# A change to a kernel

A Trainium2 kernel in Tile for eight cores. Each change is traced through the code before it is run; then its result is given, and at the end why.

## The inputs

From the reference program:

~~~python
kernel_name = 'mk_seq_preln_d1_jaxref_r8_daf3a8'
~~~

The reference program's inputs, by name, type and shape, before any split over the cores:

~~~text
L0_attn_x: bfloat16 [1, 2048, 256]
L0_attn_global_tokens: bfloat16 [1, 16, 256]
L0_attn_ln_scale: bfloat16 [256]
L0_attn_ln_bias: bfloat16 [256]
L0_attn_Wq: bfloat16 [256, 256]
L0_attn_Wk: bfloat16 [256, 256]
L0_attn_Wv: bfloat16 [256, 256]
L0_attn_Wo: bfloat16 [256, 256]
L0_ffn_gate_w: bfloat16 [64, 256]
L0_ffn_w_gate: bfloat16 [64, 176, 256]
L0_ffn_w_up: bfloat16 [64, 176, 256]
L0_ffn_w_down: bfloat16 [64, 256, 176]
L0_ffn_sh_gate: bfloat16 [352, 256]
L0_ffn_sh_up: bfloat16 [352, 256]
L0_ffn_sh_down: bfloat16 [256, 352]
~~~

## The kernel

This version passes the check below. Parts that the changes do not touch are left out, as marked.

~~~python
import contextlib
import numpy as np
import ml_dtypes
import concourse.bass as bass
from concourse import mybir
from concourse.kernels.custom_comms.mesh import (
    tile_mesh_allgather_device,
    tile_mesh_alltoall_device,
)
BF = mybir.dt.bfloat16
F32 = mybir.dt.float32
ALU = mybir.AluOpType
ACT = mybir.ActivationFunctionType
AX = mybir.AxisListType
GROUPS = [list(range(8))]
D = 256
NEG = -30000.0
CAP = 32
EXPERT_CAP = 384.0
EPS = 1e-5
PAY = 320
def input_shard_spec():
    return {}
def _constants():
    p = np.arange(128)
    ident = np.eye(128, dtype=np.float32)
# ... lines 27 to 35 left out
    before = np.stack([np.broadcast_to((np.arange(8) < c)[None, :], (128, 8)) for c in range(8)])
    percore = np.concatenate([np.stack([first] + [mask] * 7), before], 2).reshape(8 * 128, 120).astype(ml_dtypes.bfloat16)
    return shared, percore
def kernel(tc, ins, outs):
# ... lines 40 to 45 left out
    with contextlib.ExitStack() as st:
        sb = st.enter_context(tc.sbuf_pool(name="sb", bufs=1))
        wk = st.enter_context(tc.sbuf_pool(name="wk", bufs=2))
        pp = st.enter_context(tc.psum_pool(name="pp", bufs=1))
        def mm_tile(name):
            return pp.tile([128, 512], F32, name=name, tag="mm", bufs=7)
        def tr_tile(name):
            return pp.tile([128, 1024], BF, name=name, tag="tr", bufs=1)
        flip = [0]
        def evac(out_ap, in_ap, eng=None):
            if eng is None:
                flip[0] ^= 1
                eng = "v" if flip[0] else "s"
            if eng == "v":
                nc.vector.tensor_copy(out_ap, in_ap)
            else:
                nc.scalar.copy(out_ap, in_ap)
        nc.scalar.preload_act_table_set("natural_log_exp_and_others")
        pid_a = nc.scalar.partition_id()
        xo = sb.tile([128, 2, D], BF, name="xo")
        xh = sb.tile([48, D], BF, name="xh")
        pcore = sb.tile([128, 120], BF, name="pcore")
        consts = sb.tile([128, 624], BF, name="consts")
        nc.scalar.dma_start(out=consts[:, 0:240], in_=cs_dram[:, 0:240])
        nc.scalar.dma_start(out=xo[:], in_=x[0, bass.ds(pid_a * 256, 256), :].rearrange("(t p) d -> p t d", p=128))
        nc.scalar.dma_start(out=xh[0:32], in_=x[0, bass.ds((pid_a * 256 + 2016) % 2048, 32), :])
        nc.scalar.dma_start(out=pcore[:], in_=cp_dram[bass.ds(pid_a * 128, 128), :])
        nc.gpsimd.dma_start(out=xh[32:48], in_=ins["L0_attn_global_tokens"][0, :, :])
        lnp = sb.tile([128, 2, 2], BF, name="lnp")
# ... lines 75 to 77 left out
        before = pcore[:, 112:120]
        ident = consts[:, 0:128]
# ... lines 80 to 82 left out
        def load_T(name, ap, cols=2):
            t = sb.tile([128, cols, ap.shape[0]], BF, name=name)
            nc.sync.dma_start_transpose(t[:], ap)
            return t
        wkc = load_T("wkc", ins["L0_attn_Wk"][:, :])
        wqc = load_T("wqc", ins["L0_attn_Wq"][:, :])
        wvT = load_T("wvT", ins["L0_attn_Wv"][:, :])
        woT = load_T("woT", ins["L0_attn_Wo"][:, :])
        pid = nc.sync.partition_id()
        wgT = load_T("wgT", ins["L0_ffn_w_gate"][:, :, :].rearrange("e f d -> (e f) d")[bass.ds(pid * 1408, 1408), :])
        wuT = load_T("wuT", ins["L0_ffn_w_up"][:, :, :].rearrange("e f d -> (e f) d")[bass.ds(pid * 1408, 1408), :])
        wd_rows = ins["L0_ffn_w_down"][:, :, :].rearrange("e d f -> (e d) f")
        wdA_ = load_T("wdA", wd_rows[bass.ds(pid * 2048, 2048), 0:128], 1)
        wdC_ = load_T("wdC", wd_rows[bass.ds(pid * 2048, 2048), 48:176], 1)
# ... lines 97 to 102 left out
        gw_raw = sb.tile([64, D], BF, name="gw_raw")
# ... lines 104 to 106 left out
        ones = sb.tile([128, 512], BF, name="ones")
        nc.vector.memset(ones[:], 1.0)
        epst = sb.tile([128, 2], F32, name="epst")
        nc.vector.memset(epst[:, 0:1], EPS)
        nc.vector.memset(epst[:, 1:2], EPS * EPS)
        mvx = sb.tile([128, 3, 2], F32, name="mvx")
        nc.vector.memset(mvx[:], 1.0)
        wqT = sb.tile([128, 2, 16, 32], BF, name="wqT")
        wkT = sb.tile([128, 2, 16, 32], BF, name="wkT")
        nc.vector.memset(wkT[:], 0.0)
        nc.vector.memset(wqT[:], 0.0)
        minus = sb.tile([128, 1], F32, name="minus")
        mxp = [sb.tile([128, 4, 4, 32], BF, name=f"mxp{t}") for t in range(2)]
        v_aug = [sb.tile([112, 2, 16, 17], BF, name=f"vaug{t}") for t in range(2)]
        lg = [sb.tile([128, 72], F32, name=f"lg{t}") for t in range(2)]
        m8 = [sb.tile([128, 10], F32, name=f"m8{t}") for t in range(2)]
        lns = sb.tile([128, 2, 2], F32, name="lns")
        nc.gpsimd.tensor_copy(lns[:], lnp[:])
        for t in range(2):
            nc.gpsimd.memset(mxp[t][:], 0.0)
            nc.gpsimd.memset(v_aug[t][:, :, :, 16:17], 1.0)
            nc.gpsimd.memset(lg[t][:, 64:72], -1e30)
            nc.gpsimd.memset(m8[t][:, 0:2], -1e30)
        identf = sb.tile([128, 128], F32, name="identf")
        nc.gpsimd.tensor_copy(identf[:], ident)
        def moments(mv_ap, src, n, tag):
            bs = wk.tile([128, 6], F32, name="bs", tag="bs" + tag)
            nc.vector.bn_stats(out=bs[:n], in_=src)
            nc.vector.bn_aggr(out=mv_ap, in_=bs[:n])
        def rstd(out_ap, var_ap, n, tag, double=False):
            l = wk.tile([128, 3], F32, name="lnv", tag="lnv" + tag)
            w = var_ap.shape[1]
            b = epst[:n, 1:2] if double else epst[:n, 0:1]
            nc.scalar.activation(l[:n, 0:w], var_ap, ACT.Ln, bias=b, scale=1.0 + EPS if double else 1.0)
            nc.scalar.activation(out_ap, l[:n, 0:w], ACT.Exp, scale=-0.5)
        xn = sb.tile([128, 2, D], BF, name="xn")
        xnh = sb.tile([48, D], BF, name="xnh")
        r12 = sb.tile([128, 3], F32, name="r12")
        xnb = sb.tile([128, 2, 4, 112], BF, name="xnb")
        def norm(t):
            nc.vector.tensor_scalar(out=xn[:, t, :], in0=xo[:, t, :], scalar1=mvx[:, t, 0:1], scalar2=r12[:, t : t + 1], op0=ALU.subtract, op1=ALU.mult)
        moments(mvx[:, 0, :], xo[:, 0, :], 128, "x0")
        moments(mvx[:, 1, :], xo[:, 1, :], 128, "x1")
        moments(mvx[0:32, 2, :], xh[0:32], 32, "xh")
        rstd(r12[:], mvx[:, :, 1], 128, "x0", True)
        norm(0)
        nc.vector.tensor_scalar(out=xnh[0:32], in0=xh[0:32], scalar1=mvx[0:32, 2, 0:1], scalar2=r12[0:32, 2:3], op0=ALU.subtract, op1=ALU.mult)
        nc.gpsimd.tensor_copy(xnh[32:48], xh[32:48])
        cmp_ = lambda w: w[:].rearrange("p k (h e) -> p k h e", h=16)
        nc.scalar.copy(wkT[:, :, :, 0:16], cmp_(wkc))
        nc.vector.tensor_scalar(out=wqT[:, :, :, 0:16], in0=cmp_(wqc), scalar1=0.25, scalar2=None, op0=ALU.mult)
        norm(1)
        def ln_v(out_ap, in_ap, k):
            nc.vector.tensor_scalar(out=out_ap, in0=in_ap, scalar1=lns[:, 0, k : k + 1], scalar2=lns[:, 1, k : k + 1], op0=ALU.mult, op1=ALU.add)
        def ln_s(out_ap, in_ap, k):
            nc.scalar.activation(out_ap, in_ap, ACT.Identity, bias=lns[:, 1, k : k + 1], scale=lns[:, 0, k : k + 1])
        def x_transposes(t):
            pst = tr_tile(f"xtr{t}")
            for k in range(2):
                nc.tensor.transpose(pst[:, k * 128 : (k + 1) * 128], xn[:, t, k * 128 : (k + 1) * 128], ident)
            if t == 0:
                for k in range(2):
                    nc.tensor.transpose(pst[:, 256 + k * 48 : 256 + (k + 1) * 48], xnh[:, k * 128 : (k + 1) * 128], ident[0:48, 0:48])
            for k in range(2):
                src = pst[:, k * 128 : (k + 1) * 128]
                f = ln_v if k == 0 else ln_s
                f(xnb[:, k, 2 * t : 2 * t + 2, 32:96], src.rearrange("p (b n) -> p b n", b=2), k)
                nh = 2 if t == 0 else 1
                f(xnb[:, k, 2 * t + 1 : 2 * t + 1 + nh, 0:32], src.rearrange("p (b n) -> p b n", b=2)[:, 0:nh, 32:64], k)
                if t == 0:
                    f(xnb[:, k, 0, 0:32], pst[:, 256 + k * 48 : 256 + k * 48 + 32], k)
            if t == 0:
                nc.vector.tensor_copy(
                    xnb[:, :, :, 96:112],
                    pst[:, 256:352].rearrange("p (k n) -> p k n", k=2)[:, :, 32:48].unsqueeze(2).to_broadcast([128, 2, 4, 16]),
                )
        nc.vector.tensor_reduce(
            out=minus[:], in_=ident.rearrange("p (g e) -> p g e", g=4)[:, :, 16:17].rearrange("p g e -> p (g e)"), axis=AX.X, op=ALU.add, negate=True
        )
        kT = [sb.tile([128, 4, 224], BF, name=f"kT{t}") for t in range(2)]
        x1 = [sb.tile([128, D], F32, name=f"x1_{t}") for t in range(2)]
        xr = [sb.tile([128, D], F32, name=f"xr{t}") for t in range(2)]
        hT = sb.tile([128, 2, 2, 128], BF, name="hT")
        send = [sb.tile([128, PAY], BF, name=f"send{t}") for t in range(2)]
        every = [sb.tile([128, 8, PAY], BF, name=f"every{t}") for t in range(2)]
        rsr = [sb.tile([128, 1], F32, name=f"rsr{t}") for t in range(2)]
        gwT = sb.tile([128, 2, 64], F32, name="gwT")
        reps = [None, None]
        msks = [None, None]
        q1 = [sb.tile([128, 4, 128], BF, name=f"q1_{t}") for t in range(2)]
        q2 = [sb.tile([128, 4, 128], BF, name=f"q2_{t}") for t in range(2)]
        S = [{}, {}]
        masks = [mask0, mask1]
        identb = ident.rearrange("p (b q) -> p b q", b=2).unsqueeze(2).to_broadcast([128, 2, 4, 64])
        def warm(n, cols=512):
            w = mm_tile("warm")
            for i in range(n):
                nc.tensor.matmul(w[:, 0:cols], ones[:, 0:128], ones[:, 0:cols], start=True, stop=True)
        def k_proj(t):
            for cp in range(2):
                ps = mm_tile("kps")
                for c in (2 * cp, 2 * cp + 1):
                    for k in range(2):
                        nc.tensor.matmul(
                            ps[:, (c % 2) * 224 : (c % 2 + 1) * 224],
                            wkT[:, k, 4 * c : 4 * c + 4, :].rearrange("p h e -> p (h e)"),
                            xnb[:, k, 2 * t : 2 * t + 2, :].rearrange("p b n -> p (b n)"),
                            start=(c % 2 == 0 and k == 0),
                            stop=(k == 1),
                            skip_group_check=True,
                        )
                dst = kT[t][:, 2 * cp : 2 * cp + 2, :].rearrange("p c n -> p (c n)")
                if cp:
                    nc.scalar.activation(dst, ps[:, 0:448], ACT.Identity, bias=minus[:], scale=1.0)
                else:
                    nc.vector.tensor_scalar(out=dst, in0=ps[:, 0:448], scalar1=minus[:], scalar2=None, op0=ALU.add)
        def q_proj(t):
            qps = mm_tile("qps")
            for c in range(4):
                for k in range(2):
                    nc.tensor.matmul(
                        qps[:, c * 128 : (c + 1) * 128],
                        wqT[:, k, 4 * c : 4 * c + 4, :].rearrange("p h e -> p (h e)"),
                        xnb[:, k, 2 * t : 2 * t + 2, 32:96],
                        start=(c == 0 and k == 0),
                        stop=False,
                        skip_group_check=True,
                    )
            nc.scalar.copy(q1[t][:], qps[:].rearrange("p (c n) -> p c n", c=4))
            S[t]["qps"] = qps
        def s1_mask(t):
            S[t]["s1"] = [mm_tile(f"s1_{g}") for g in range(4)]
            for g in range(4):
                nc.tensor.matmul(
                    S[t]["s1"][g][:, 0:448], ident, masks[t].unsqueeze(1).to_broadcast([128, 4, 112]), start=True, stop=False, skip_group_check=True
                )
        def s1_scores(t, cs):
            s1 = S[t]["s1"]
            for c in cs:
                for b in range(2):
                    for g in range(4):
                        nc.tensor.matmul(
                            s1[g][64 * b : 64 * b + 64, c * 112 : (c + 1) * 112],
                            q1[t][32 * g : 32 * g + 32, c, 64 * b : 64 * b + 64],
                            kT[t][32 * g : 32 * g + 32, c, b * 112 : (b + 1) * 112],
                            start=False,
                            stop=(c == 3),
                            tile_position=(32 * g, 64 * b),
                            skip_group_check=True,
                        )
            if cs[-1] == 3:
                for g in range(4):
                    nc.vector.tensor_reduce(out=mxp[t][:, :, g, 16], in_=s1[g][:, 0:448].rearrange("p (c n) -> p c n", c=4), axis=AX.X, op=ALU.max)
        def v_proj(t):
            ps = mm_tile("vps")
            for b in range(2):
                for k in range(2):
                    nc.tensor.matmul(ps[0:112, b * 256 : (b + 1) * 256], xnb[:, k, 2 * t + b, :], wvT[:, k, :], start=(b == 0 and k == 0), stop=(k == 1), skip_group_check=True)
            nc.scalar.copy(v_aug[t][:, :, :, 0:16], ps[0:112, :].rearrange("p (b h e) -> p b h e", b=2, h=16))
        def s2_mask(t):
            S[t]["s2"] = [mm_tile(f"s2_{g}") for g in range(4)]
            for g in range(4):
                nc.tensor.matmul(S[t]["s2"][g][0:112, :], masks[t][:, 0:112], identb, start=True, stop=False, skip_group_check=True)
        def max_in(t):
            qps = S[t]["qps"]
            for c in range(4):
                nc.tensor.matmul(
                    qps[:, c * 128 : (c + 1) * 128], mxp[t][:, c].rearrange("p g e -> p (g e)"), ident, start=False, stop=(c == 3), skip_group_check=True
                )
            nc.scalar.copy(q2[t][:, 0:2], qps[:, 0:256].rearrange("p (c n) -> p c n", c=2))
            nc.vector.tensor_copy(q2[t][:, 2:4], qps[:, 256:512].rearrange("p (c n) -> p c n", c=2))
        def s2_scores(t):
# ... lines 279 to 291 left out
            S[t]["pT"] = []
            for g in range(4):
                p_ = wk.tile([112, 512], BF, name="pT", tag=f"pT{g}")
                nc.scalar.activation(p_[:], s2[g][0:112, :], ACT.Exp)
                S[t]["pT"].append(p_)
        def residual(t):
            r1 = wk.tile([128, 1], F32, name="r1", tag="r1")
            rstd(r1[:], mvx[:, t : t + 1, 1], 128, f"x1{t}")
            tmp = wk.tile([128, D], F32, name="xrt", tag="xrt")
            nc.gpsimd.tensor_scalar(out=tmp[:], in0=xo[:, t, :], scalar1=mvx[:, t, 0:1], scalar2=r1[:], op0=ALU.subtract, op1=ALU.mult)
            nc.gpsimd.tensor_tensor(out=xr[t][:], in0=tmp[:], in1=xo[:, t, :], op=ALU.add)
        def pv(t):
# ... lines 304 to 318 left out
            rec = wk.tile([128, 16], F32, name="rec", tag="rec")
            nc.vector.reciprocal(rec[:], o3[:, :, 16])
            on = wk.tile([128, 16, 16], BF, name="on", tag="on")
# ... lines 322 to 324 left out
        def o_transpose(t):
            onf = S[t]["on"][:].rearrange("p h e -> p (h e)")
            pst = tr_tile("otr")
            for k in range(2):
                nc.tensor.transpose(pst[:, k * 128 : (k + 1) * 128], onf[:, k * 128 : (k + 1) * 128], ident)
            oT = wk.tile([128, 2, 128], BF, name="oT", tag="oT")
            nc.vector.tensor_copy(oT[:], pst[:, 0:256].rearrange("p (k n) -> p k n", k=2))
            S[t]["oT"] = oT
        def o_proj(t):
            yps = mm_tile("yps")
            for k in range(2):
                nc.tensor.matmul(yps[:, 0:256], S[t]["oT"][:, k, :], woT[:, k, :], start=(k == 0), stop=(k == 1))
            nc.vector.tensor_tensor(out=x1[t][:], in0=xr[t][:], in1=yps[:, 0:256], op=ALU.add)
        def router_prep():
            gs = wk.tile([64, 1], F32, name="gs", tag="gs")
            nc.vector.tensor_reduce(out=gs[:], in_=gw_raw[:], axis=AX.X, op=ALU.add)
            gm = wk.tile([64, 1], F32, name="gm", tag="gm")
            nc.vector.tensor_scalar(out=gm[:], in0=gs[:], scalar1=1.0 / D, scalar2=None, op0=ALU.mult)
            gwc = wk.tile([64, D], F32, name="gwc", tag="gwc")
            nc.vector.tensor_scalar(out=gwc[:], in0=gw_raw[:], scalar1=gm[:], scalar2=None, op0=ALU.subtract)
            ps = mm_tile("gwt")
            for k in range(2):
                nc.tensor.transpose(ps[:, k * 64 : k * 64 + 64], gwc[:, k * 128 : (k + 1) * 128], identf[0:64, 0:64])
            nc.vector.tensor_copy(gwT[:], ps[:, 0:128].rearrange("p (k d) -> p k d", k=2))
        def r_transpose(t):
            ps = mm_tile("x1t")
            for k in range(2):
                nc.tensor.transpose(ps[:, k * 128 : (k + 1) * 128], x1[t][:, k * 128 : (k + 1) * 128], identf[:])
            x1T = wk.tile([128, 2, 128], F32, name="x1T", tag="x1T")
            nc.scalar.copy(x1T[:, 0, :], ps[:, 0:128])
            nc.vector.tensor_copy(x1T[:, 1, :], ps[:, 128:256])
            S[t]["x1T"] = x1T
        def r_logits(t):
            lps = mm_tile("lps")
            for k in range(2):
                nc.tensor.matmul(lps[:, 0:64], S[t]["x1T"][:, k, :], gwT[:, k, :], start=(k == 0), stop=(k == 1))
            nc.scalar.copy(lg[t][:, 0:64], lps[:, 0:64])
            nc.vector.max(out=m8[t][:, 2:10], in_=lps[:, 0:64])
            rep = sb.tile([128, 72], F32, name=f"rep{t}")
            nc.vector.match_replace(out=rep[:], in_to_replace=m8[t][:, 0:8], in_values=lg[t][:], imm_value=-3e30)
            msk = sb.tile([128, 64], BF, name=f"msk{t}")
            nc.vector.tensor_scalar(out=msk[:], in0=rep[:, 0:64], scalar1=-2e30, scalar2=None, op0=ALU.is_lt)
            reps[t] = rep
            msks[t] = msk
            mv = sb.tile([128, 2], F32, name=f"mvr{t}")
            moments(mv[:], x1[t][:], 128, f"r{t}")
            rstd(rsr[t][:], mv[:, 1:2], 128, f"r{t}")
            nc.vector.tensor_scalar(out=send[t][:, 0:256], in0=x1[t][:], scalar1=mv[:, 0:1], scalar2=rsr[t][:], op0=ALU.subtract, op1=ALU.mult)
        def r_positions(t):
            cps = mm_tile("cps")
            nc.tensor.matmul(cps[:, 0:64], upper, msks[t][:], start=True, stop=True)
            nc.vector.tensor_tensor(out=send[t][:, 256:320], in0=cps[:, 0:64], in1=msks[t][:], op=ALU.mult)
            tile_mesh_allgather_device(tc, every[t][:], send[t][:], "R p f -> S p R f", replica_groups=GROUPS)
        wts = [None, None]
        def weights(t):
            nm = wk.tile([128, 1], F32, name="nm", tag="nm")
            nc.vector.tensor_scalar(out=nm[:], in0=m8[t][:, 2:3], scalar1=rsr[t][:], scalar2=-1.0, op0=ALU.mult, op1=ALU.mult)
            ex = wk.tile([128, 64], F32, name="ex", tag="ex")
            zz = wk.tile([128, 2], F32, name="zz", tag="zz")
            nc.scalar.activation(ex[:], lg[t][:, 0:64], ACT.Exp, bias=nm[:], scale=rsr[t][:], accum_out=zz[:, 0:1])
            em = wk.tile([128, 64], F32, name="em", tag="em")
            nc.vector.scalar_tensor_tensor(out=em[:], in0=reps[t][:, 0:64], scalar=-2e30, in1=ex[:], op0=ALU.is_lt, op1=ALU.mult, accum_out=zz[:, 1:2])
            den = wk.tile([128, 1], F32, name="den", tag="den")
            nc.vector.scalar_tensor_tensor(out=den[:], in0=zz[:, 0:1], scalar=1e-20, in1=zz[:, 1:2], op0=ALU.mult, op1=ALU.add)
            nc.vector.reciprocal(den[:], den[:])
            w = sb.tile([128, 64], F32, name=f"w{t}")
            nc.vector.tensor_scalar(out=w[:], in0=em[:], scalar1=den[:], scalar2=None, op0=ALU.mult)
            wts[t] = w
            pst = tr_tile("htr")
            for k in range(2):
                nc.tensor.transpose(pst[:, k * 128 : (k + 1) * 128], send[t][:, k * 128 : (k + 1) * 128], ident)
            nc.vector.tensor_copy(hT[:, :, t, :], pst[:, 0:256].rearrange("p (k n) -> p k n", k=2))
        with tc.manual_schedule(engines={mybir.EngineType.PE}):
            warm(9)
            s1_mask(0)
            x_transposes(0)
            k_proj(0)
            q_proj(0)
            x_transposes(1)
            s1_scores(0, [0, 1, 2, 3])
            k_proj(1)
            v_proj(0)
            residual(0)
            s2_mask(0)
            max_in(0)
            s2_scores(0)
            q_proj(1)
            v_proj(1)
            router_prep()
            pv(0)
            s1_mask(1)
            o_transpose(0)
            s1_scores(1, [0, 1])
            o_proj(0)
            s1_scores(1, [2, 3])
            r_transpose(0)
            residual(1)
            s2_mask(1)
            r_logits(0)
            max_in(1)
            r_positions(0)
            s2_scores(1)
            pv(1)
            o_transpose(1)
            o_proj(1)
            r_transpose(1)
            r_logits(1)
            r_positions(1)
        weights(0)
        weights(1)
        nc.gpsimd.tensor_copy(wdC_[0:64], wdC_[64:128])
        ash = sb.tile([128, 3, 256], BF, name="ash")
        sh = [(0, 128), (128, 96), (224, 128)]
        def shared_expert():
            for m, (f0, n) in enumerate(sh):
                ps = mm_tile("shgu")
                for z, w in enumerate((sgT, suT)):
                    for k in range(2):
                        nc.tensor.matmul(
                            ps[0:n, z * 256 : (z + 1) * 256],
                            w[:, k, f0 : f0 + n],
                            hT[:, k].rearrange("p t n -> p (t n)"),
                            start=(z == 0 and k == 0),
                            stop=(k == 1),
                            skip_group_check=True,
                        )
                s_ = wk.tile([128, 256], BF, name="shs", tag="shs")
                nc.scalar.activation(s_[0:n], ps[0:n, 0:256], ACT.Silu)
                nc.vector.tensor_tensor(out=ash[0:n, m, :], in0=s_[0:n], in1=ps[0:n, 256:512], op=ALU.mult)
        sd_chunks = [sdT[:, 0, :], sdT[0:96, 1, :], sdT2[:, 0, :]]
        owT = [sb.tile([128, 16, 128], BF, name=f"owT{t}") for t in range(2)]
        sel = [sb.tile([128, 8, 64], BF, name=f"sel{t}") for t in range(2)]
        slots4 = slots.rearrange("p (s i) -> p s i", s=CAP).unsqueeze(1)
        base = sb.tile([128, 2, 64], F32, name="base")
        def bases():
            bps = mm_tile("base")
            for t in range(2):
                nc.vector.tensor_scalar(out=sel[t][:], in0=every[t][:, :, 256:320], scalar1=0.5, scalar2=None, op0=ALU.is_gt)
            for z in range(2):
                for t in range(2):
                    for o in range(8):
                        nc.tensor.matmul(
                            bps[:, z * 64 : z * 64 + 64],
                            before[:, o : o + 1].to_broadcast([128, 128]),
                            sel[t][:, o, :],
                            start=(z == 0 and t == 0 and o == 0),
                            stop=(z == 0 and t == 1 and o == 7),
                            skip_group_check=True,
                        )
            nc.tensor.matmul(bps[:, 64:128], ones[:, 0:128], msks[0][:], start=False, stop=True, skip_group_check=True)
            nc.vector.tensor_copy(base[:], bps[:, 0:128].rearrange("p (z e) -> p z e", z=2))
        def combine_weights(t):
            posm = send[t][:, 256:320]
            gp = wk.tile([128, 64], F32, name="gp", tag="gp")
            nc.vector.tensor_tensor(out=gp[:], in0=base[:, t, :], in1=posm, op=ALU.add)
            wv = sb.tile([128, 64], BF, name=f"wv{t}")
            nc.vector.scalar_tensor_tensor(out=wv[:], in0=gp[:], scalar=EXPERT_CAP, in1=wts[t][:], op0=ALU.is_le, op1=ALU.mult)
            ohm = wk.tile([128, 8, CAP, 8], BF, name="ohm", tag="ohm", bufs=1)
            ow = wk.tile([128, 8, CAP, 8], BF, name="ow", tag="ow", bufs=1)
            v4 = lambda a: a.rearrange("p (c i) -> p c i", c=8).unsqueeze(2)
            for c in range(0, 8, 4):
                shp = [128, 4, CAP, 8]
                nc.vector.tensor_tensor(out=ohm[:, c : c + 4], in0=v4(posm)[:, c : c + 4].to_broadcast(shp), in1=slots4.to_broadcast(shp), op=ALU.is_equal)
                nc.gpsimd.tensor_tensor(out=ow[:, c : c + 4], in0=ohm[:, c : c + 4], in1=v4(wv[:])[:, c : c + 4].to_broadcast(shp), op=ALU.mult)
            for c2 in range(2):
# ... lines 490 to 494 left out
                evac(owT[t][:, 8 * c2 : 8 * c2 + 8].rearrange("p q n -> p (q n)"), pst[:])
        oh = [sb.tile([128, 8, CAP, 8], BF, name=f"oh{t}") for t in range(2)]
        xT = [sb.tile([128, 2, 8, 8 * CAP], BF, name=f"xT{t}") for t in range(2)]
        aA = [sb.tile([128, 8, 256], BF, name=f"aA{t}") for t in range(2)]
        aC = [sb.tile([128, 8, 128], BF, name=f"aC{t}") for t in range(2)]
        recv = {}
        def dispatch(t):
            for o in range(0, 8, 2):
                shp = [128, 2, CAP, 8]
                pm = every[t][:, o : o + 2, bass.ds(pid_v * 8 + 256, 8)].unsqueeze(2)
                nc.vector.tensor_tensor(out=oh[t][:, o : o + 2], in0=pm.to_broadcast(shp), in1=slots4.to_broadcast(shp), op=ALU.is_equal)
            for o in range(8):
                ps = mm_tile("dps")
                for j in range(2):
                    nc.tensor.matmul(
                        ps[:, j * 256 : (j + 1) * 256],
                        every[t][:, o, j * 128 : (j + 1) * 128],
                        oh[t][:, o].rearrange("p s i -> p (s i)"),
                        start=(j == 0),
                        stop=(j == 1),
                        skip_group_check=True,
                    )
                evac(xT[t][:, :, :, o * CAP : (o + 1) * CAP].rearrange("p j i s -> p j s i"), ps[:].rearrange("p (j s i) -> p j s i", j=2, s=CAP))
        def gate_up(t, ep):
# ... lines 519 to 545 left out
            sA = wk.tile([128, 512], BF, name="sA", tag="sA")
            sC = wk.tile([128, 256], BF, name="sC", tag="sC")
# ... lines 548 to 551 left out
        def down(t, qd):
            eo = wk.tile([128, 8, D], BF, name="eo", tag="eo")
# ... lines 554 to 583 left out
            rc = sb.tile([128, 8, D], BF, name=f"rc{t}{qd}")
            tile_mesh_alltoall_device(tc, rc[:], eo[:], "R p S f -> S p R f", replica_groups=GROUPS)
            recv[t, qd] = rc
        def final(t):
            fps = mm_tile("fps")
            for m in range(3):
                nc.tensor.matmul(fps[:, 0:256], ash[0 : sh[m][1], m, t * 128 : (t + 1) * 128], sd_chunks[m], start=(m == 0), stop=False)
            for qd in range(2):
                for r in range(8):
                    nc.tensor.matmul(fps[:, 0:256], owT[t][:, 2 * r + qd, :], recv[t, qd][:, r, :], start=False, stop=(qd == 1 and r == 7))
            fo = sb.tile([128, D], BF, name=f"fo{t}")
            nc.vector.tensor_tensor(out=fo[:], in0=x1[t][:], in1=fps[:, 0:256], op=ALU.add)
            fall = sb.tile([128, 8, D], BF, name=f"fall{t}")
            tile_mesh_allgather_device(tc, fall[:], fo[:], "R p f -> S p R f", replica_groups=GROUPS)
            nc.sync.dma_start(out=out[0, :, :].rearrange("(o t p) d -> t p o d", t=2, p=128)[t], in_=fall[:])
        dispatch(0)
        gate_up(0, 0)
        gate_up(0, 1)
        gate_up(0, 2)
        gate_up(0, 3)
        shared_expert()
        down(0, 0)
        dispatch(1)
        down(0, 1)
        bases()
        combine_weights(0)
        gate_up(1, 0)
        gate_up(1, 1)
        combine_weights(1)
        gate_up(1, 2)
        final(0)
        gate_up(1, 3)
        down(1, 0)
        down(1, 1)
        final(1)
~~~

## The check

Each version is built for the chip and then run in the instruction-level simulator with its race detector on. The run must end, and the outputs must be finite and agree with the reference within bounds. A version can fail by a data race, a semaphore race, a deadlock, NaN or inf, wrong values, a read of memory that it has not written, or a refusal by the build. The simulator fills memory that was never written with NaN and refuses most reads of bytes that still belong to an earlier tile. Tile gives a tile its slot at its first write; tiles of one tag take their slots in the order in which the code first writes them, while other ready work may be reordered; a deadlock over slots is found when the kernel is built.

## Change 1, to the kernel above

~~~diff
--- before.py
+++ after.py
@@ -60,17 +60,19 @@
                 nc.vector.tensor_copy(out_ap, in_ap)
             else:
                 nc.scalar.copy(out_ap, in_ap)
-        nc.scalar.preload_act_table_set("natural_log_exp_and_others")
-        pid_a = nc.scalar.partition_id()
         xo = sb.tile([128, 2, D], BF, name="xo")
-        xh = sb.tile([48, D], BF, name="xh")
+        xh = sb.tile([80, D], BF, name="xh")
         pcore = sb.tile([128, 120], BF, name="pcore")
         consts = sb.tile([128, 624], BF, name="consts")
+        pid = nc.sync.partition_id()
+        nc.sync.dma_start(out=xo[:], in_=x[0, bass.ds(pid * 256, 256), :].rearrange("(t p) d -> p t d", p=128))
+        nc.sync.dma_start(out=xh[0:32], in_=x[0, bass.ds((pid * 256 + 2016) % 2048, 32), :])
+        nc.sync.dma_start(out=xh[32:64], in_=x[0, bass.ds(pid * 256 + 96, 32), :])
         nc.scalar.dma_start(out=consts[:, 0:240], in_=cs_dram[:, 0:240])
-        nc.scalar.dma_start(out=xo[:], in_=x[0, bass.ds(pid_a * 256, 256), :].rearrange("(t p) d -> p t d", p=128))
-        nc.scalar.dma_start(out=xh[0:32], in_=x[0, bass.ds((pid_a * 256 + 2016) % 2048, 32), :])
+        pid_a = nc.scalar.partition_id()
         nc.scalar.dma_start(out=pcore[:], in_=cp_dram[bass.ds(pid_a * 128, 128), :])
-        nc.gpsimd.dma_start(out=xh[32:48], in_=ins["L0_attn_global_tokens"][0, :, :])
+        nc.scalar.preload_act_table_set("natural_log_exp_and_others")
+        nc.gpsimd.dma_start(out=xh[64:80], in_=ins["L0_attn_global_tokens"][0, :, :])
         lnp = sb.tile([128, 2, 2], BF, name="lnp")
         nc.gpsimd.dma_start(out=lnp[:, 0, :], in_=ins["L0_attn_ln_scale"][:].rearrange("(c p) -> p c", p=128))
         nc.gpsimd.dma_start(out=lnp[:, 1, :], in_=ins["L0_attn_ln_bias"][:].rearrange("(c p) -> p c", p=128))
@@ -88,7 +90,6 @@
         wqc = load_T("wqc", ins["L0_attn_Wq"][:, :])
         wvT = load_T("wvT", ins["L0_attn_Wv"][:, :])
         woT = load_T("woT", ins["L0_attn_Wo"][:, :])
-        pid = nc.sync.partition_id()
         wgT = load_T("wgT", ins["L0_ffn_w_gate"][:, :, :].rearrange("e f d -> (e f) d")[bass.ds(pid * 1408, 1408), :])
         wuT = load_T("wuT", ins["L0_ffn_w_up"][:, :, :].rearrange("e f d -> (e f) d")[bass.ds(pid * 1408, 1408), :])
         wd_rows = ins["L0_ffn_w_down"][:, :, :].rearrange("e d f -> (e d) f")
@@ -121,12 +122,18 @@
         lg = [sb.tile([128, 72], F32, name=f"lg{t}") for t in range(2)]
         m8 = [sb.tile([128, 10], F32, name=f"m8{t}") for t in range(2)]
         lns = sb.tile([128, 2, 2], F32, name="lns")
+        xnh = sb.tile([80, D], BF, name="xnh")
         nc.gpsimd.tensor_copy(lns[:], lnp[:])
+        nc.gpsimd.tensor_copy(xnh[64:80], xh[64:80])
         for t in range(2):
             nc.gpsimd.memset(mxp[t][:], 0.0)
             nc.gpsimd.memset(v_aug[t][:, :, :, 16:17], 1.0)
             nc.gpsimd.memset(lg[t][:, 64:72], -1e30)
             nc.gpsimd.memset(m8[t][:, 0:2], -1e30)
+        nhalf = sb.tile([128, 1], F32, name="nhalf")
+        nc.gpsimd.memset(nhalf[:], -0.5)
+        econst = sb.tile([128, 64], F32, name="econst")
+        nc.gpsimd.memset(econst[:], float(np.e))
         identf = sb.tile([128, 128], F32, name="identf")
         nc.gpsimd.tensor_copy(identf[:], ident)
         def moments(mv_ap, src, n, tag):
@@ -140,55 +147,50 @@
             nc.scalar.activation(l[:n, 0:w], var_ap, ACT.Ln, bias=b, scale=1.0 + EPS if double else 1.0)
             nc.scalar.activation(out_ap, l[:n, 0:w], ACT.Exp, scale=-0.5)
         xn = sb.tile([128, 2, D], BF, name="xn")
-        xnh = sb.tile([48, D], BF, name="xnh")
         r12 = sb.tile([128, 3], F32, name="r12")
         xnb = sb.tile([128, 2, 4, 112], BF, name="xnb")
-        def norm(t):
-            nc.vector.tensor_scalar(out=xn[:, t, :], in0=xo[:, t, :], scalar1=mvx[:, t, 0:1], scalar2=r12[:, t : t + 1], op0=ALU.subtract, op1=ALU.mult)
-        moments(mvx[:, 0, :], xo[:, 0, :], 128, "x0")
-        moments(mvx[:, 1, :], xo[:, 1, :], 128, "x1")
-        moments(mvx[0:32, 2, :], xh[0:32], 32, "xh")
-        rstd(r12[:], mvx[:, :, 1], 128, "x0", True)
-        norm(0)
-        nc.vector.tensor_scalar(out=xnh[0:32], in0=xh[0:32], scalar1=mvx[0:32, 2, 0:1], scalar2=r12[0:32, 2:3], op0=ALU.subtract, op1=ALU.mult)
-        nc.gpsimd.tensor_copy(xnh[32:48], xh[32:48])
+        def norm(dst, src, n, i):
+            nc.vector.tensor_scalar(out=dst, in0=src, scalar1=mvx[0:n, i, 0:1], scalar2=r12[0:n, i : i + 1], op0=ALU.subtract, op1=ALU.mult)
+        def x_norms():
+            moments(mvx[:, 0, :], xo[:, 0, :], 128, "x0")
+            moments(mvx[0:64, 1, :], xh[0:64], 64, "xh")
+            rstd(r12[:, 0:2], mvx[:, 0:2, 1], 128, "x0", True)
+            moments(mvx[:, 2, :], xo[:, 1, :], 128, "x1")
+            norm(xn[:, 0, :], xo[:, 0, :], 128, 0)
+            norm(xnh[0:64], xh[0:64], 64, 1)
+        def x_norm_b():
+            rstd(r12[:, 2:3], mvx[:, 2:3, 1], 128, "x1", True)
+            norm(xn[:, 1, :], xo[:, 1, :], 128, 2)
         cmp_ = lambda w: w[:].rearrange("p k (h e) -> p k h e", h=16)
-        nc.scalar.copy(wkT[:, :, :, 0:16], cmp_(wkc))
-        nc.vector.tensor_scalar(out=wqT[:, :, :, 0:16], in0=cmp_(wqc), scalar1=0.25, scalar2=None, op0=ALU.mult)
-        norm(1)
-        def ln_v(out_ap, in_ap, k):
-            nc.vector.tensor_scalar(out=out_ap, in0=in_ap, scalar1=lns[:, 0, k : k + 1], scalar2=lns[:, 1, k : k + 1], op0=ALU.mult, op1=ALU.add)
-        def ln_s(out_ap, in_ap, k):
-            nc.scalar.activation(out_ap, in_ap, ACT.Identity, bias=lns[:, 1, k : k + 1], scale=lns[:, 0, k : k + 1])
         def x_transposes(t):
             pst = tr_tile(f"xtr{t}")
             for k in range(2):
-                nc.tensor.transpose(pst[:, k * 128 : (k + 1) * 128], xn[:, t, k * 128 : (k + 1) * 128], ident)
-            if t == 0:
-                for k in range(2):
-                    nc.tensor.transpose(pst[:, 256 + k * 48 : 256 + (k + 1) * 48], xnh[:, k * 128 : (k + 1) * 128], ident[0:48, 0:48])
-            for k in range(2):
-                src = pst[:, k * 128 : (k + 1) * 128]
-                f = ln_v if k == 0 else ln_s
-                f(xnb[:, k, 2 * t : 2 * t + 2, 32:96], src.rearrange("p (b n) -> p b n", b=2), k)
-                nh = 2 if t == 0 else 1
-                f(xnb[:, k, 2 * t + 1 : 2 * t + 1 + nh, 0:32], src.rearrange("p (b n) -> p b n", b=2)[:, 0:nh, 32:64], k)
+                ks = slice(k * 128, (k + 1) * 128)
+                nc.tensor.transpose(pst[:, k * 160 + 32 : k * 160 + 160], xn[:, t, ks], ident)
+                nc.tensor.transpose(pst[:, k * 160 : k * 160 + 32], xnh[32 * t : 32 * t + 32, ks], ident[32 * t : 32 * t + 32, 32 * t : 32 * t + 32])
                 if t == 0:
-                    f(xnb[:, k, 0, 0:32], pst[:, 256 + k * 48 : 256 + k * 48 + 32], k)
+                    nc.tensor.transpose(pst[:, 320 + k * 16 : 336 + k * 16], xnh[64:80, ks], ident[64:80, 64:80])
+            for k in range(2):
+                src = bass.AP(pst.tensor, pst[:, k * 160 : k * 160 + 1].offset, [list(pst[:].ap[0]), [64, 2], [1, 96]])
+                dst = xnb[:, k, 2 * t : 2 * t + 2, 0:96]
+                if k == 0:
+                    nc.vector.tensor_scalar(out=dst, in0=src, scalar1=lns[:, 0, k : k + 1], scalar2=lns[:, 1, k : k + 1], op0=ALU.mult, op1=ALU.add)
+                else:
+                    nc.scalar.activation(dst, src, ACT.Identity, bias=lns[:, 1, k : k + 1], scale=lns[:, 0, k : k + 1])
             if t == 0:
                 nc.vector.tensor_copy(
-                    xnb[:, :, :, 96:112],
-                    pst[:, 256:352].rearrange("p (k n) -> p k n", k=2)[:, :, 32:48].unsqueeze(2).to_broadcast([128, 2, 4, 16]),
+                    xnb[:, :, :, 96:112], pst[:, 320:352].rearrange("p (k n) -> p k n", k=2).unsqueeze(2).to_broadcast([128, 2, 4, 16])
                 )
-        nc.vector.tensor_reduce(
-            out=minus[:], in_=ident.rearrange("p (g e) -> p g e", g=4)[:, :, 16:17].rearrange("p g e -> p (g e)"), axis=AX.X, op=ALU.add, negate=True
-        )
+        def make_minus():
+            cols = ident.rearrange("p (g e) -> p g e", g=4)[:, :, 16:17].rearrange("p g e -> p (g e)")
+            nc.vector.tensor_reduce(out=minus[:], in_=cols, axis=AX.X, op=ALU.add, negate=True)
         kT = [sb.tile([128, 4, 224], BF, name=f"kT{t}") for t in range(2)]
         x1 = [sb.tile([128, D], F32, name=f"x1_{t}") for t in range(2)]
         xr = [sb.tile([128, D], F32, name=f"xr{t}") for t in range(2)]
         hT = sb.tile([128, 2, 2, 128], BF, name="hT")
         send = [sb.tile([128, PAY], BF, name=f"send{t}") for t in range(2)]
         every = [sb.tile([128, 8, PAY], BF, name=f"every{t}") for t in range(2)]
+        mvr = [sb.tile([128, 2], F32, name=f"mvr{t}") for t in range(2)]
         rsr = [sb.tile([128, 1], F32, name=f"rsr{t}") for t in range(2)]
         gwT = sb.tile([128, 2, 64], F32, name="gwT")
         reps = [None, None]
@@ -254,9 +256,11 @@
                             tile_position=(32 * g, 64 * b),
                             skip_group_check=True,
                         )
-            if cs[-1] == 3:
-                for g in range(4):
-                    nc.vector.tensor_reduce(out=mxp[t][:, :, g, 16], in_=s1[g][:, 0:448].rearrange("p (c n) -> p c n", c=4), axis=AX.X, op=ALU.max)
+        def s1_max(t):
+            for g in range(4):
+                nc.vector.tensor_reduce(
+                    out=mxp[t][:, :, g, 16], in_=S[t]["s1"][g][:, 0:448].rearrange("p (c n) -> p c n", c=4), axis=AX.X, op=ALU.max
+                )
         def v_proj(t):
             ps = mm_tile("vps")
             for b in range(2):
@@ -289,16 +293,20 @@
                             tile_position=(32 * g, 0),
                             skip_group_check=True,
                         )
+        def exps(t):
+            s2 = S[t]["s2"]
             S[t]["pT"] = []
             for g in range(4):
                 p_ = wk.tile([112, 512], BF, name="pT", tag=f"pT{g}")
                 nc.scalar.activation(p_[:], s2[g][0:112, :], ACT.Exp)
                 S[t]["pT"].append(p_)
         def residual(t):
+            i = 2 * t
             r1 = wk.tile([128, 1], F32, name="r1", tag="r1")
-            rstd(r1[:], mvx[:, t : t + 1, 1], 128, f"x1{t}")
+            nc.gpsimd.tensor_scalar(out=r1[:], in0=mvx[:, i, 1:2], scalar1=EPS, scalar2=None, op0=ALU.add)
+            nc.gpsimd.tensor_tensor(out=r1[:], in0=r1[:], in1=nhalf[:], op=ALU.pow)
             tmp = wk.tile([128, D], F32, name="xrt", tag="xrt")
-            nc.gpsimd.tensor_scalar(out=tmp[:], in0=xo[:, t, :], scalar1=mvx[:, t, 0:1], scalar2=r1[:], op0=ALU.subtract, op1=ALU.mult)
+            nc.gpsimd.tensor_scalar(out=tmp[:], in0=xo[:, t, :], scalar1=mvx[:, i, 0:1], scalar2=r1[:], op0=ALU.subtract, op1=ALU.mult)
             nc.gpsimd.tensor_tensor(out=xr[t][:], in0=tmp[:], in1=xo[:, t, :], op=ALU.add)
         def pv(t):
             ops = mm_tile("ops")
@@ -316,6 +324,9 @@
                             tile_position=(0, 64 * b),
                             skip_group_check=True,
                         )
+            S[t]["o3"] = o3
+        def pv_norm(t):
+            o3 = S[t]["o3"]
             rec = wk.tile([128, 16], F32, name="rec", tag="rec")
             nc.vector.reciprocal(rec[:], o3[:, :, 16])
             on = wk.tile([128, 16, 16], BF, name="on", tag="on")
@@ -335,6 +346,9 @@
             for k in range(2):
                 nc.tensor.matmul(yps[:, 0:256], S[t]["oT"][:, k, :], woT[:, k, :], start=(k == 0), stop=(k == 1))
             nc.vector.tensor_tensor(out=x1[t][:], in0=xr[t][:], in1=yps[:, 0:256], op=ALU.add)
+            moments(mvr[t][:], x1[t][:], 128, f"r{t}")
+            nc.vector.tensor_scalar(out=rsr[t][:], in0=mvr[t][:, 1:2], scalar1=EPS, scalar2=None, op0=ALU.add)
+            nc.gpsimd.tensor_tensor(out=rsr[t][:], in0=rsr[t][:], in1=nhalf[:], op=ALU.pow)
         def router_prep():
             gs = wk.tile([64, 1], F32, name="gs", tag="gs")
             nc.vector.tensor_reduce(out=gs[:], in_=gw_raw[:], axis=AX.X, op=ALU.add)
@@ -366,22 +380,20 @@
             nc.vector.tensor_scalar(out=msk[:], in0=rep[:, 0:64], scalar1=-2e30, scalar2=None, op0=ALU.is_lt)
             reps[t] = rep
             msks[t] = msk
-            mv = sb.tile([128, 2], F32, name=f"mvr{t}")
-            moments(mv[:], x1[t][:], 128, f"r{t}")
-            rstd(rsr[t][:], mv[:, 1:2], 128, f"r{t}")
-            nc.vector.tensor_scalar(out=send[t][:, 0:256], in0=x1[t][:], scalar1=mv[:, 0:1], scalar2=rsr[t][:], op0=ALU.subtract, op1=ALU.mult)
         def r_positions(t):
             cps = mm_tile("cps")
             nc.tensor.matmul(cps[:, 0:64], upper, msks[t][:], start=True, stop=True)
+            nc.vector.tensor_scalar(out=send[t][:, 0:256], in0=x1[t][:], scalar1=mvr[t][:, 0:1], scalar2=rsr[t][:], op0=ALU.subtract, op1=ALU.mult)
             nc.vector.tensor_tensor(out=send[t][:, 256:320], in0=cps[:, 0:64], in1=msks[t][:], op=ALU.mult)
             tile_mesh_allgather_device(tc, every[t][:], send[t][:], "R p f -> S p R f", replica_groups=GROUPS)
         wts = [None, None]
         def weights(t):
-            nm = wk.tile([128, 1], F32, name="nm", tag="nm")
-            nc.vector.tensor_scalar(out=nm[:], in0=m8[t][:, 2:3], scalar1=rsr[t][:], scalar2=-1.0, op0=ALU.mult, op1=ALU.mult)
+            ng = wk.tile([128, 64], F32, name="ng", tag="ng")
+            nc.vector.tensor_scalar(out=ng[:], in0=lg[t][:, 0:64], scalar1=m8[t][:, 2:3], scalar2=rsr[t][:], op0=ALU.subtract, op1=ALU.mult)
             ex = wk.tile([128, 64], F32, name="ex", tag="ex")
+            nc.gpsimd.tensor_tensor(out=ex[:], in0=econst[:], in1=ng[:], op=ALU.pow)
             zz = wk.tile([128, 2], F32, name="zz", tag="zz")
-            nc.scalar.activation(ex[:], lg[t][:, 0:64], ACT.Exp, bias=nm[:], scale=rsr[t][:], accum_out=zz[:, 0:1])
+            nc.vector.tensor_reduce(out=zz[:, 0:1], in_=ex[:], axis=AX.X, op=ALU.add)
             em = wk.tile([128, 64], F32, name="em", tag="em")
             nc.vector.scalar_tensor_tensor(out=em[:], in0=reps[t][:, 0:64], scalar=-2e30, in1=ex[:], op0=ALU.is_lt, op1=ALU.mult, accum_out=zz[:, 1:2])
             den = wk.tile([128, 1], F32, name="den", tag="den")
@@ -390,53 +402,16 @@
             w = sb.tile([128, 64], F32, name=f"w{t}")
             nc.vector.tensor_scalar(out=w[:], in0=em[:], scalar1=den[:], scalar2=None, op0=ALU.mult)
             wts[t] = w
+        def h_transpose(t):
             pst = tr_tile("htr")
             for k in range(2):
                 nc.tensor.transpose(pst[:, k * 128 : (k + 1) * 128], send[t][:, k * 128 : (k + 1) * 128], ident)
             nc.vector.tensor_copy(hT[:, :, t, :], pst[:, 0:256].rearrange("p (k n) -> p k n", k=2))
-        with tc.manual_schedule(engines={mybir.EngineType.PE}):
-            warm(9)
-            s1_mask(0)
-            x_transposes(0)
-            k_proj(0)
-            q_proj(0)
-            x_transposes(1)
-            s1_scores(0, [0, 1, 2, 3])
-            k_proj(1)
-            v_proj(0)
-            residual(0)
-            s2_mask(0)
-            max_in(0)
-            s2_scores(0)
-            q_proj(1)
-            v_proj(1)
-            router_prep()
-            pv(0)
-            s1_mask(1)
-            o_transpose(0)
-            s1_scores(1, [0, 1])
-            o_proj(0)
-            s1_scores(1, [2, 3])
-            r_transpose(0)
-            residual(1)
-            s2_mask(1)
-            r_logits(0)
-            max_in(1)
-            r_positions(0)
-            s2_scores(1)
-            pv(1)
-            o_transpose(1)
-            o_proj(1)
-            r_transpose(1)
-            r_logits(1)
-            r_positions(1)
-        weights(0)
-        weights(1)
-        nc.gpsimd.tensor_copy(wdC_[0:64], wdC_[64:128])
         ash = sb.tile([128, 3, 256], BF, name="ash")
         sh = [(0, 128), (128, 96), (224, 128)]
-        def shared_expert():
-            for m, (f0, n) in enumerate(sh):
+        def shared_expert(ms):
+            for m in ms:
+                f0, n = sh[m]
                 ps = mm_tile("shgu")
                 for z, w in enumerate((sgT, suT)):
                     for k in range(2):
@@ -473,37 +448,41 @@
                         )
             nc.tensor.matmul(bps[:, 64:128], ones[:, 0:128], msks[0][:], start=False, stop=True, skip_group_check=True)
             nc.vector.tensor_copy(base[:], bps[:, 0:128].rearrange("p (z e) -> p z e", z=2))
+        ohm = [sb.tile([128, 8, CAP, 8], BF, name=f"ohm{t}") for t in range(2)]
+        v4 = lambda a: a.rearrange("p (c i) -> p c i", c=8).unsqueeze(2)
+        def own_onehot(t):
+            shp = [128, 8, CAP, 8]
+            nc.vector.tensor_tensor(out=ohm[t][:], in0=v4(send[t][:, 256:320]).to_broadcast(shp), in1=slots4.to_broadcast(shp), op=ALU.is_equal)
         def combine_weights(t):
             posm = send[t][:, 256:320]
             gp = wk.tile([128, 64], F32, name="gp", tag="gp")
             nc.vector.tensor_tensor(out=gp[:], in0=base[:, t, :], in1=posm, op=ALU.add)
             wv = sb.tile([128, 64], BF, name=f"wv{t}")
             nc.vector.scalar_tensor_tensor(out=wv[:], in0=gp[:], scalar=EXPERT_CAP, in1=wts[t][:], op0=ALU.is_le, op1=ALU.mult)
-            ohm = wk.tile([128, 8, CAP, 8], BF, name="ohm", tag="ohm", bufs=1)
-            ow = wk.tile([128, 8, CAP, 8], BF, name="ow", tag="ow", bufs=1)
-            v4 = lambda a: a.rearrange("p (c i) -> p c i", c=8).unsqueeze(2)
-            for c in range(0, 8, 4):
-                shp = [128, 4, CAP, 8]
-                nc.vector.tensor_tensor(out=ohm[:, c : c + 4], in0=v4(posm)[:, c : c + 4].to_broadcast(shp), in1=slots4.to_broadcast(shp), op=ALU.is_equal)
-                nc.gpsimd.tensor_tensor(out=ow[:, c : c + 4], in0=ohm[:, c : c + 4], in1=v4(wv[:])[:, c : c + 4].to_broadcast(shp), op=ALU.mult)
+            ow = ohm[t]
+            shp = [128, 8, CAP, 8]
+            nc.vector.tensor_tensor(out=ow[:], in0=ow[:], in1=v4(wv[:]).to_broadcast(shp), op=ALU.mult)
+        def combine_transposes(t):
+            ow = ohm[t]
             for c2 in range(2):
                 pst = tr_tile("owt")
                 for i in range(8):
                     c, qd = 4 * c2 + i // 2, i % 2
                     for e4 in range(4):
                         nc.tensor.transpose(pst[32 * e4 : 32 * e4 + 32, i * 128 : (i + 1) * 128], ow[:, c, :, 4 * qd + e4], ident, tile_position=(0, 32 * e4))
-                evac(owT[t][:, 8 * c2 : 8 * c2 + 8].rearrange("p q n -> p (q n)"), pst[:])
+                evac(owT[t][:, 8 * c2 : 8 * c2 + 8].rearrange("p q n -> p (q n)"), pst[:], "s")
         oh = [sb.tile([128, 8, CAP, 8], BF, name=f"oh{t}") for t in range(2)]
         xT = [sb.tile([128, 2, 8, 8 * CAP], BF, name=f"xT{t}") for t in range(2)]
         aA = [sb.tile([128, 8, 256], BF, name=f"aA{t}") for t in range(2)]
         aC = [sb.tile([128, 8, 128], BF, name=f"aC{t}") for t in range(2)]
         recv = {}
-        def dispatch(t):
+        def onehot(t):
             for o in range(0, 8, 2):
                 shp = [128, 2, CAP, 8]
                 pm = every[t][:, o : o + 2, bass.ds(pid_v * 8 + 256, 8)].unsqueeze(2)
                 nc.vector.tensor_tensor(out=oh[t][:, o : o + 2], in0=pm.to_broadcast(shp), in1=slots4.to_broadcast(shp), op=ALU.is_equal)
-            for o in range(8):
+        def dispatch(t, os_):
+            for o in os_:
                 ps = mm_tile("dps")
                 for j in range(2):
                     nc.tensor.matmul(
@@ -514,7 +493,11 @@
                         stop=(j == 1),
                         skip_group_check=True,
                     )
-                evac(xT[t][:, :, :, o * CAP : (o + 1) * CAP].rearrange("p j i s -> p j s i"), ps[:].rearrange("p (j s i) -> p j s i", j=2, s=CAP))
+                evac(
+                    xT[t][:, :, :, o * CAP : (o + 1) * CAP].rearrange("p j i s -> p j s i"),
+                    ps[:].rearrange("p (j s i) -> p j s i", j=2, s=CAP),
+                    "v" if o % 2 else "s",
+                )
         def gate_up(t, ep):
             gA, uA, cgu = mm_tile("gA"), mm_tile("uA"), mm_tile("cgu")
             for dst, w in ((gA, wgT), (uA, wuT)):
@@ -584,35 +567,112 @@
             rc = sb.tile([128, 8, D], BF, name=f"rc{t}{qd}")
             tile_mesh_alltoall_device(tc, rc[:], eo[:], "R p S f -> S p R f", replica_groups=GROUPS)
             recv[t, qd] = rc
-        def final(t):
+        def final_a(t):
             fps = mm_tile("fps")
+            S[t]["fps"] = fps
             for m in range(3):
                 nc.tensor.matmul(fps[:, 0:256], ash[0 : sh[m][1], m, t * 128 : (t + 1) * 128], sd_chunks[m], start=(m == 0), stop=False)
-            for qd in range(2):
+        def final_b(t, qd):
+                fps = S[t]["fps"]
                 for r in range(8):
                     nc.tensor.matmul(fps[:, 0:256], owT[t][:, 2 * r + qd, :], recv[t, qd][:, r, :], start=False, stop=(qd == 1 and r == 7))
+        def final_c(t):
+            fps = S[t]["fps"]
             fo = sb.tile([128, D], BF, name=f"fo{t}")
             nc.vector.tensor_tensor(out=fo[:], in0=x1[t][:], in1=fps[:, 0:256], op=ALU.add)
             fall = sb.tile([128, 8, D], BF, name=f"fall{t}")
             tile_mesh_allgather_device(tc, fall[:], fo[:], "R p f -> S p R f", replica_groups=GROUPS)
             nc.sync.dma_start(out=out[0, :, :].rearrange("(o t p) d -> t p o d", t=2, p=128)[t], in_=fall[:])
-        dispatch(0)
-        gate_up(0, 0)
-        gate_up(0, 1)
-        gate_up(0, 2)
-        gate_up(0, 3)
-        shared_expert()
-        down(0, 0)
-        dispatch(1)
-        down(0, 1)
-        bases()
-        combine_weights(0)
-        gate_up(1, 0)
-        gate_up(1, 1)
-        combine_weights(1)
-        gate_up(1, 2)
-        final(0)
-        gate_up(1, 3)
-        down(1, 0)
-        down(1, 1)
-        final(1)
+        ET = mybir.EngineType
+        nc.gpsimd.tensor_copy(wdC_[0:64], wdC_[64:128])
+        with tc.manual_schedule(engines={ET.PE, ET.Activation, ET.DVE}):
+            warm(8)
+            x_norms()
+            s1_mask(0)
+            warm(4)
+            make_minus()
+            nc.scalar.copy(wkT[:, :, :, 0:16], cmp_(wkc))
+            x_transposes(0)
+            nc.vector.tensor_scalar(out=wqT[:, :, :, 0:16], in0=cmp_(wqc), scalar1=0.25, scalar2=None, op0=ALU.mult)
+            warm(2)
+            k_proj(0)
+            q_proj(0)
+            x_norm_b()
+            x_transposes(1)
+            s1_scores(0, [0, 1, 2, 3])
+            s1_max(0)
+            v_proj(0)
+            k_proj(1)
+            s2_mask(0)
+            max_in(0)
+            warm(2, 256)
+            s2_scores(0)
+            exps(0)
+            router_prep()
+            q_proj(1)
+            v_proj(1)
+            residual(0)
+            residual(1)
+            pv(0)
+            pv_norm(0)
+            s1_mask(1)
+            o_transpose(0)
+            warm(1)
+            o_proj(0)
+            s1_scores(1, [0, 1])
+            r_transpose(0)
+            s1_scores(1, [2, 3])
+            r_logits(0)
+            warm(3, 256)
+            r_positions(0)
+            s1_max(1)
+            s2_mask(1)
+            max_in(1)
+            weights(0)
+            s2_scores(1)
+            exps(1)
+            nc.scalar.preload_act_table_set("silu_and_others")
+            h_transpose(0)
+            own_onehot(0)
+            onehot(0)
+            dispatch(0, [0, 1, 2, 3])
+            pv(1)
+            pv_norm(1)
+            dispatch(0, [4, 5, 6, 7])
+            o_transpose(1)
+            gate_up(0, 0)
+            o_proj(1)
+            gate_up(0, 1)
+            r_transpose(1)
+            gate_up(0, 2)
+            r_logits(1)
+            down(0, 0)
+            r_positions(1)
+            gate_up(0, 3)
+            h_transpose(1)
+            weights(1)
+            own_onehot(1)
+            shared_expert([0, 1])
+            down(0, 1)
+            onehot(1)
+            dispatch(1, range(8))
+            shared_expert([2])
+            gate_up(1, 0)
+            bases()
+            combine_weights(0)
+            gate_up(1, 1)
+            combine_transposes(0)
+            combine_weights(1)
+            gate_up(1, 2)
+            combine_transposes(1)
+            final_a(0)
+            final_b(0, 0)
+            final_b(0, 1)
+            final_c(0)
+            down(1, 0)
+            gate_up(1, 3)
+            down(1, 1)
+            final_a(1)
+            final_b(1, 0)
+            final_b(1, 1)
+            final_c(1)
~~~

### Trace

1. Hunks in order.
 - Input loads: `xo`, `xh` move to the sync queue; `xh` grows to 80 partitions; `pid` is read earlier; the global tokens go to `xh[64:80]`.
 - The later `pid` line goes.
 - `xnh` becomes [80, D]; new `nhalf`, `econst`.
 - `norm`, `x_norms`, `x_norm_b`, `x_transposes` are rewritten: `mvx` rows, the `pst` layout (tag `tr`, one bank), `xnb`.
 - `s1_max`, `exps`, `pv_norm`, `h_transpose`, `onehot`, `own_onehot`, `combine_transposes`, `final_a/b/c` are split out.
 - `residual`, `o_proj` and `weights` use gpsimd `ALU.pow`; `mvr` is allocated early.
 - `ohm` becomes two `sb` tiles, multiplied in place.
 - Manual scheduling covers PE, Activation and DVE over the whole body in a new order.

2. Loads. `xh[0:32]` holds the 32 rows before the core's block, `xh[32:64]` rows `pid * 256 + 96` to +127, and `xh[64:80]` the 16 global tokens. All 80 rows are written. `xnh[0:64]` is written by `norm(xnh[0:64], xh[0:64], 64, 1)` and `xnh[64:80]` by the gpsimd copy. `pid` is set before its first use and still exists for `wgT`. Nothing is unwritten here.

3. Moments. `mvx` row 0 is xo tile 0, row 1 is the halo (64 partitions), row 2 is xo tile 1. `rstd(r12[:, 0:2], mvx[:, 0:2, 1], ...)` reads partitions 64 to 127 of row 1: are they defined? `nc.vector.memset(mvx[:], 1.0)` fills them. `residual` uses `i = 2 * t`, giving rows 0 and 2, which match xo tiles 0 and 1. `norm(xn[:, 1, :], xo[:, 1, :], 128, 2)` agrees.

4. Window AP. For k, `pst` columns k*160 to +31 hold the halo and +32 to +159 the 128 tokens. `[64, 2], [1, 96]` gives block 0 columns 0..95, that is halo plus tokens 0..63, and block 1 columns 64..159, that is tokens 32..127. The old code gave block 1 tokens 32..63 as its halo and 64..127 as its body: equal. For t=1 the halo is tokens 96..127 of tile 0, equal to the old `nh = 2` write into block 2. The globals sit at 320..351. The largest column is 351 of 1024. Every run is even in length and starts on an even column, so the paired 2-byte writes of transposes land properly. The values are right.

5. How do those transposes use the array? For t=0, k=0 the PE order is:
 - `xn[:, 0, 0:128]`, K=128, all rows, into columns 32..159;
 - `xnh[0:32, ks]` with `ident[0:32, 0:32]`, K=32 on partitions 0..31, into columns 0..31;
 - `xnh[64:80, ks]` with `ident[64:80, 64:80]`, K=16 on partitions 64..79, into columns 320..335.
 The contraction operands begin at partitions 0 and 64, so the second and third are row tiles (0,0) and (64,0). Both write all 128 output partitions of `pst`, and `pst` is [128, 1024] bf16, 2048 bytes, exactly one bank. Does something order them?

6. They are adjacent on PE. The Trainium skill's TensorE page says matmuls on distinct row groups run concurrently, starts about 4 ns apart. Its PSUM page says different row tiles may not write one bank at the same time, that software must prevent it, and that two such TensorE writes into one bank × quadrant raise the collision error. Tile gives two TensorE instructions queue order only, which is not enough across row tiles. Disjoint columns do not help, since the rule is by bank. No instruction of another engine sits between them and no wait is created. So the pair can collide.

7. Was this present before? The old code transposed `xnh[:, ...]` as one K=48 block from partition 0, so every transpose into `pst` started at row 0. `s1_scores` gives each row group g its own tile `s1[g]`. In the new t=1 call the halo transposes at row 32 alternate with K=128 transposes, which use every row and cannot run beside them. Only t=0 has the adjacent pair, at k=0 and again at k=1.

8. Manual order and `mm` slots (7). Early: `s1` takes four and the warm tiles rotate; `k_proj(0)` needs two, `qps` one. At `v_proj(0)`, live tiles are four `s1`, `qps` and `vps`, six; `s1_max(0)` stands earlier on DVE, so `k_proj(1)` gets slots. At `s1_mask(1)`: `qps` of t=1 plus four leaves two for `warm`, `yps`, `x1t`, `lps`, `cps`, each drained by an instruction written before the next demand. `s2_mask(1)` follows `s1_max(1)`. Later `fps` is one beside three per `gate_up`. No wait points at a later instruction.

9. `tr` has one slot: xtr0, xtr1, otr, htr, otr, htr, then four owt. Each evacuation is written right after its transposes, before the next tile. No cycle.

10. Collectives. `onehot(0)` waits on `every[0]`, sent by `r_positions(0)` earlier. `final_b(0, 1)` waits on `down(0, 1)`, earlier. `bases()` follows `r_positions(1)`. All cores run one order, so no core waits on an unsent message in the printed lines.

11. `down(0, 0)` now precedes `gate_up(0, 3)`. Which experts it reads is in left-out lines; two quads over four `ep` values suggests ep 0 and 1, but this is not settled here.

12. Power. `(var + EPS) ** -0.5` on gpsimd equals the removed Ln/Exp form; operands are SBUF F32, so no PSUM reaches gpsimd. `e ** ((lg - max) * rsr)` equals the old Exp; `zz[:, 0:1]` is now a reduce over 64. The Trainium skill does not say whether gpsimd takes pow.

13. `ohm[t]` is written by `own_onehot(t)` before `combine_weights(t)` multiplies it in place, and the transposes read it afterwards. Two tiles of 4 KiB replace `ohm` and `ow` of 4 KiB each; space barely grows.

14. Activation tables. Exp work ends with `exps(1)`, then the silu set is loaded; later scalar work is Silu and copies in the printed lines. `weights` no longer needs Exp.

15. Weighing. Values, slots and writers close. What stays open is the pair in `x_transposes(0)`: row tile 0 then row tile 64 into one bank, back to back, unordered beyond the queue. It comes early and on every core. The doubt is whether the detector models concurrency within PE; left-out lines and pow are smaller doubts. The forecast is a PSUM bank conflict.

Verdict before the run: it fails with a data race (chance of passing: 42 in 100).

### Result

The version failed with a data race.

~~~text
concourse.bass_interp.WorkerRaceCondition: Worker process crashed during simulation: 1 (exit code 1), 2 (exit code 1), 3 (exit code 1), 4 (exit code 1), 5 (exit code 1), 6 (exit code 1), 7 (exit code 1)
Worker 1 raised bass_rust.PsumBankConflict: PSUM bank conflict (core 0): PE WRITE(xtr0_268) and the earlier PE WRITE(xtr0_268) both use PSUM bank 7, partitions 0-31, and nothing orders them: the earlier instruction is PE instruction #36 and engine PE is only synchronized with PE instructions through #0. PSUM collision: two Tensor Engine matmuls from different row tiles (stationary operands at SBUF partitions 0 and 64, tiling mode 32x128) write the same PSUM bank quadrant (partitions 0-127 and 0-127) without ordering. The PE array runs different row tiles of one tiling mode concurrently; on trn [cut]
Prior Instruction I-270 :  PE Matmult out=[dt.bfloat16@xtr0_268_set:[[1024, 128], [1, 32]]] in=[dt.bfloat16@consts_106_set:[[624, 32], [1, 32]], dt.bfloat16@xnh_171_set:[[256, 32], [1, 128]]] start_tensor_calc=True stop_tensor_calc=True is_transpose=True tile_size=(32, 128) tile_position=(0, 0) ldweights=False  layer=timed_kernel
Current Instruction I-271 :  PE Matmult out=[dt.bfloat16@xtr0_268_set+320:[[1024, 128], [1, 16]]] in=[dt.bfloat16@consts_106_set+40000:[[624, 16], [1, 16]], dt.bfloat16@xnh_171_set+16384:[[256, 16], [1, 128]]] start_tensor_calc=True stop_tensor_calc=True is_transpose=True tile_size=(32, 128) tile_position=(64, 0) ldweights=False  layer=timed_kernel
Prior Instruction Traceback:
File "kernel.py", line 595, in kernel
x_transposes(0)
File "kernel.py", line 170, in x_transposes
nc.tensor.transpose(pst[:, k * 160 : k * 160 + 32], xnh[32 * t : 32 * t + 32, ks], ident[32 * t : 32 * t + 32, 32 * t : 32 * t + 32])
~~~

## Trying a fix

Steps 5 to 7 found it: I-270 is the halo transpose into `xtr0`, PE #36, row tile 0; I-271 is the globals transpose at column 320, row tile 64. Bank 7 is the `tr` bank; the message is cut after "on trn". The globals must leave that shared 32x128 mode.

~~~diff
--- before.py
+++ after.py
@@ -170,5 +170,5 @@
                 nc.tensor.transpose(pst[:, k * 160 : k * 160 + 32], xnh[32 * t : 32 * t + 32, ks], ident[32 * t : 32 * t + 32, 32 * t : 32 * t + 32])
                 if t == 0:
-                    nc.tensor.transpose(pst[:, 320 + k * 16 : 336 + k * 16], xnh[64:80, ks], ident[64:80, 64:80])
+                    nc.tensor.transpose(pst[:, 320 + k * 80 : 400 + k * 80], xnh[:, ks], ident[0:80, 0:80])
             for k in range(2):
                 src = bass.AP(pst.tensor, pst[:, k * 160 : k * 160 + 1].offset, [list(pst[:].ap[0]), [64, 2], [1, 96]])
@@ -180,5 +180,6 @@
             if t == 0:
                 nc.vector.tensor_copy(
-                    xnb[:, :, :, 96:112], pst[:, 320:352].rearrange("p (k n) -> p k n", k=2).unsqueeze(2).to_broadcast([128, 2, 4, 16])
+                    xnb[:, :, :, 96:112],
+                    pst[:, 320:480].rearrange("p (k n) -> p k n", k=2)[:, :, 64:80].unsqueeze(2).to_broadcast([128, 2, 4, 16]),
                 )
         def make_minus():
~~~

The globals now come from an 80-row transpose starting at partition 0, so in `x_transposes(0)` no stationary operand starts at 64. Its columns end at 479 of 1024, and columns 64 to 79 of each block hold the globals. All 80 rows of `xnh` are written. The remaining risks are the detector's view of mixed 32-row and 128-row modes, `ALU.pow`, and the left-out lines of `down` that run before `gate_up(0, 3)`. A pass is more likely than not. Chance of passing: 74 in 100.

The patched version passed the check.

The pass confirms that the conflict in `xtr0` is gone and that the new order, the `ALU.pow` instructions in `residual`, `o_proj` and `weights`, and the early `down` build and run; no chip ran the patched version. The patch cures the fault and adds no wait; it gives up only the 16-row transpose, since 80 rows now go through for 16. "The globals must leave that shared 32x128 mode" is too strong: a bank of their own would also separate the pair.

## Why change 1 failed

The message and the Trainium skill's PSUM page give the rule that decides the case: different row tiles of one tiling mode may not write one PSUM bank and quadrant at the same time, and software has to order them. Disjoint columns are no help.

Before the change the halo and the globals were one 48-row transpose starting at partition 0, so `pst` had no second row tile.

A chip is open to the same fault: that page reports measured collisions between row tiles, error 1004 or silently wrong sums. This kernel's pair on a chip is not run.

The trace in hindsight. The forecast was right. Steps 5 and 6 decided it. Step 15's doubt, whether the detector models concurrency within PE, is settled: it does.

Step 8's six at `v_proj(0)` stands as an upper count. The fuller point is `q_proj(0)`, where four `s1`, two `kps` and `qps` can take all seven slots.

Step 11 rested on left-out lines and said so. Step 14's claim about scalar work also covers only printed lines. The failing version was built and reached the simulator, so the build found no deadlock over slots. Its run stops too early to settle pow; the patched version keeps both pow and the new order, and passed.

To carry over. When a transpose or matmul is split into pieces whose operands start at different partitions, work out each piece's row tile, and check that two pieces on different row tiles of one tiling mode, with nothing but queue order between them, do not write the same PSUM bank and quadrant.
